# Adaptive layer-norm block with causal attention and squared-ReLU feed-forward

A Trainium2 kernel in Tile, and a series of changes to it. Each change is traced through the code, then its result is given.

The kernel walks 16 stages, each 512 rows of one of 8 batches, and for every stage runs layer norm, causal attention over 16 heads, a second layer norm and a gated feed-forward. Heads are padded to 32 partitions so that four share one tile: row `HD` of `q` carries the negated row maximum and row `HD` of `k` carries a one, while a column of ones in `v` yields the softmax sum. TensorE does all matrix products and transposes into three two-bank `ps` tiles and two one-bank `o` tiles, ScalarE and VectorE evacuate them, ScalarE computes the exponentials, and VectorE and GpSimd do the elementwise work. The `merge` function interleaves `attend` for one stage with `post` of the stage before, `prep` of the stage after and the next `maxima`. Semaphores generated from the recorded tile accesses order the engines, and each tag's slots bound how far the stages run ahead.

## The reference

~~~python
import numpy as np
import jax
import jax.numpy as jnp
def _softmax(x, axis=-1):
    return jax.nn.softmax(x, axis=axis)
def _gelu(x):
    return jax.nn.gelu(x, approximate=True)
def _silu(x):
    return jax.nn.silu(x)
def _sigmoid(x):
    return jax.nn.sigmoid(x)
def _layernorm(x, axis=-1, eps=1e-05):
    m = jnp.mean(x, axis=axis, keepdims=True)
    v = jnp.var(x, axis=axis, keepdims=True)
    return (x - m) / jnp.sqrt(v + eps)
def _scatter_add(tgt, idx, src, axis=0):
    return tgt.at[idx].add(src)
def _segment_sum(src, seg, n):
    return jax.ops.segment_sum(src, seg, n)
kernel_name = 'mk_adaln_d1_jaxref_r4_ba4b26'
def setup_inputs(seed: int=0):
    np.random.seed(seed)
    _w = jnp.asarray
    def _L0_attn_setup():
        import jax, jax.numpy as jnp
        import numpy as np
        NUM_HEADS = 16
        key = jax.random.key(seed)
        k1, k2, k3, k4 = jax.random.split(key, 4)
        B, N, D = (4, 512, 256)
        inputs = jax.random.normal(k1, (B, N, D), dtype=jnp.float32)
        w_in = jax.random.normal(k2, (3 * D, D), dtype=jnp.float32) * D ** (-0.5)
        w_out = jax.random.normal(k3, (D, D), dtype=jnp.float32) * D ** (-0.5)
        b_out = jax.random.normal(k4, (D,), dtype=jnp.float32) * 0.02
        return {'inputs': inputs, 'w_in': w_in, 'w_out': w_out, 'b_out': b_out}
    _L0_attn_in = _L0_attn_setup()
    def _L0_ffn_setup():
        import jax, jax.numpy as jnp
        import numpy as np
        DIM = 256
        def _reference_tuple_inner(x, W_r, W_k, W_v, mu_r, mu_k):
            B, T, C = x.shape
            x_prev = jnp.concatenate([jnp.zeros((B, 1, C), x.dtype), x[:, :-1, :]], axis=1)
            xr = mu_r * x + (1.0 - mu_r) * x_prev
            xk = mu_k * x + (1.0 - mu_k) * x_prev
            r = jax.nn.sigmoid(jnp.einsum('btc,dc->btd', xr, W_r))
            k = jnp.einsum('btc,dc->btd', xk, W_k)
            k_act = jnp.square(jax.nn.relu(k))
            out = r * jnp.einsum('btc,dc->btd', k_act, W_v)
            new_state = x[:, -1, :]
            return (out, new_state)
        key = jax.random.key(seed)
        ks = jax.random.split(key, 6)
        B, T, C = (8, 512, DIM)
        x = jax.random.normal(ks[0], (B, T, C), dtype=jnp.float32)
        s = 1.0 / np.sqrt(C)
        W_r = jax.random.uniform(ks[1], (C, C), jnp.float32, -s, s)
        W_k = jax.random.uniform(ks[2], (C, C), jnp.float32, -s, s)
        W_v = jax.random.uniform(ks[3], (C, C), jnp.float32, -s, s)
        mu_r = jax.random.uniform(ks[4], (C,), jnp.float32)
        mu_k = jax.random.uniform(ks[5], (C,), jnp.float32)
        return {'x': x, 'W_r': W_r, 'W_k': W_k, 'W_v': W_v, 'mu_r': mu_r, 'mu_k': mu_k}
    _L0_ffn_in = _L0_ffn_setup()
    _L0_c = _w((lambda *s: np.random.randn(*s).astype(np.float32) * 0.05)(8, 256))
    _L0_wmod = _w((lambda *s: np.random.randn(*s).astype(np.float32) * 0.05)(256, 6 * 256) * 256 ** (-0.5))
    _d = {'L0_attn_inputs': _L0_attn_in['inputs'], 'L0_attn_w_in': _L0_attn_in['w_in'], 'L0_attn_w_out': _L0_attn_in['w_out'], 'L0_attn_b_out': _L0_attn_in['b_out'], 'L0_ffn_W_r': _L0_ffn_in['W_r'], 'L0_ffn_W_k': _L0_ffn_in['W_k'], 'L0_ffn_W_v': _L0_ffn_in['W_v'], 'L0_ffn_mu_r': _L0_ffn_in['mu_r'], 'L0_ffn_mu_k': _L0_ffn_in['mu_k'], 'L0_c': _L0_c, 'L0_wmod': _L0_wmod}
    _x0 = _d['L0_attn_inputs']
    _d['L0_attn_inputs'] = jax.random.normal(jax.random.fold_in(jax.random.key(seed), 1), (8, 1024, 256), dtype=_x0.dtype)
    del _x0
    return _d
def reference(L0_attn_inputs, L0_attn_w_in, L0_attn_w_out, L0_attn_b_out, L0_ffn_W_r, L0_ffn_W_k, L0_ffn_W_v, L0_ffn_mu_r, L0_ffn_mu_k, L0_c, L0_wmod):
    def _L0_attn_ref(inputs, w_in, w_out, b_out):
        import jax, jax.numpy as jnp
        import numpy as np
        NUM_HEADS = 16
        B, N, D = inputs.shape
        H = NUM_HEADS
        Hd = D // H
        qkv = jnp.einsum('bnd,ed->bne', inputs, w_in)
        q, k, v = jnp.split(qkv, 3, axis=-1)
        q = q.reshape(B, N, H, Hd).transpose(0, 2, 1, 3)
        k = k.reshape(B, N, H, Hd).transpose(0, 2, 1, 3)
        v = v.reshape(B, N, H, Hd).transpose(0, 2, 1, 3)
        scores = jnp.einsum('bhqd,bhkd->bhqk', q, k) * Hd ** (-0.5)
        causal = jnp.triu(jnp.ones((N, N), dtype=bool), k=1)
        scores = jnp.where(causal, -jnp.inf, scores)
        attn = jax.nn.softmax(scores, axis=-1)
        out = jnp.einsum('bhqk,bhkd->bhqd', attn, v)
        out = out.transpose(0, 2, 1, 3).reshape(B, N, D)
        return jnp.einsum('bnd,ed->bne', out, w_out) + b_out
    def _L0_ffn_ref(x, W_r, W_k, W_v, mu_r, mu_k):
        import jax, jax.numpy as jnp
        import numpy as np
        DIM = 256
        def _reference_tuple_inner(x, W_r, W_k, W_v, mu_r, mu_k):
            B, T, C = x.shape
            x_prev = jnp.concatenate([jnp.zeros((B, 1, C), x.dtype), x[:, :-1, :]], axis=1)
            xr = mu_r * x + (1.0 - mu_r) * x_prev
            xk = mu_k * x + (1.0 - mu_k) * x_prev
            r = jax.nn.sigmoid(jnp.einsum('btc,dc->btd', xr, W_r))
            k = jnp.einsum('btc,dc->btd', xk, W_k)
            k_act = jnp.square(jax.nn.relu(k))
            out = r * jnp.einsum('btc,dc->btd', k_act, W_v)
            new_state = x[:, -1, :]
            return (out, new_state)
        return _reference_tuple_inner(x, W_r, W_k, W_v, mu_r, mu_k)[0]
    x = L0_attn_inputs
    mod = (_silu(L0_c) @ L0_wmod).reshape(L0_c.shape[0], 6, 1, -1)
    sa, ca, ga, sb, cb, gb = (mod[:, 0], mod[:, 1], mod[:, 2], mod[:, 3], mod[:, 4], mod[:, 5])
    ga = (2 * (ga >= 0) - 1) * jnp.maximum(jnp.abs(ga), 0.25)
    gb = (2 * (gb >= 0) - 1) * jnp.maximum(jnp.abs(gb), 0.25)
    h = _layernorm(x, axis=-1) * (1 + ca) + sa
    x = x + ga * _L0_attn_ref(h, L0_attn_w_in, L0_attn_w_out, L0_attn_b_out)
    h = _layernorm(x, axis=-1) * (1 + cb) + sb
    x = x + gb * _L0_ffn_ref(h, L0_ffn_W_r, L0_ffn_W_k, L0_ffn_W_v, L0_ffn_mu_r, L0_ffn_mu_k)
    return x
_drawn_inputs = setup_inputs
def setup_inputs(seed=0):
    import zlib
    import numpy as np
    out = dict(_drawn_inputs(seed))
    spreads = {}
    factors = {'L0_attn_b_out': 25.454,
     'L0_ffn_W_r': 8.0,
     'L0_ffn_W_k': 3.02,
     'L0_ffn_W_v': 2.769,
     'L0_ffn_mu_r': 8.0,
     'L0_ffn_mu_k': 5.006}
    for name, (base, spread) in spreads.items():
        noise = np.random.default_rng([zlib.crc32(name.encode()), seed]).standard_normal(out[name].shape)
        drawn = base * np.exp(spread * noise) if base else spread * noise
        out[name] = jnp.asarray(drawn.astype(out[name].dtype))
    for name, factor in factors.items():
        out[name] = (out[name] * factor).astype(out[name].dtype)
    return out
~~~

## The kernel

This version passes the check below.

~~~python
from contextlib import ExitStack
import concourse.bass as bass
import concourse.tile as tile
from concourse import mybir
from concourse.masks import make_causal_mask, make_identity
from concourse._compat import with_exitstack
F32 = mybir.dt.float32
AF = mybir.ActivationFunctionType
ALU = mybir.AluOpType
AX = mybir.AxisListType
PSUM = bass.MemoryType.PSUM
P = 128
B, N, D = 8, 1024, 256
H, HD = 16, 16
DC = D // P
CW = 512
NC = N // CW
NT = CW // P
HG = 4
NG = H // HG
ST = 32
EPS = 1e-5
SCALE = HD**-0.5
MASKED = -1e30
LAG = 2
def merge(main, fill):
    done = 0
    for n, step in enumerate(main):
        step()
        upto = (n + 1) * len(fill) // len(main)
        while done < upto:
            fill[done]()
            done += 1
    for step in fill[done:]:
        step()
def part(steps, n, of):
    return steps[n * len(steps) // of : (n + 1) * len(steps) // of]
@with_exitstack
def adaln_block(
    ctx: ExitStack,
    tc: tile.TileContext,
    x: bass.AP,
    wqk: bass.AP,
    wv: bass.AP,
    wo: bass.AP,
    b_out: bass.AP,
    w_r: bass.AP,
    w_k: bass.AP,
    w_v: bass.AP,
    mu_r: bass.AP,
    mu_k: bass.AP,
    cT: bass.AP,
    wmod: bass.AP,
    out: bass.AP,
):
    nc = tc.nc
    const = ctx.enter_context(tc.tile_pool(name="const", bufs=1))
    sb = ctx.enter_context(tc.tile_pool(name="sb", bufs=1))
    psp = ctx.enter_context(tc.tile_pool(name="psp", bufs=3, space=PSUM))
    pso = ctx.enter_context(tc.tile_pool(name="pso", bufs=2, space=PSUM))
    def ps(name):
        return psp.tile([P, 1024], F32, tag="ps", name=name)
    stages = [(b, c) for b in range(B) for c in range(NC)]
    S = [dict() for _ in stages]
    def load_x(s):
        b, c = stages[s]
        S[s]["x"] = sb.tile([P, NT, D], F32, tag="x", bufs=4, name=f"x{s}")
        nc.sync.dma_start(
            S[s]["x"],
            x[b, c * CW : (c + 1) * CW, :].rearrange("(t p) d -> p t d", p=P),
        )
    load_x(0)
    def load(ap, cols, name):
        t = const.tile([P, DC, cols], F32, tag=name, name=name)
        nc.sync.dma_start(t, ap.rearrange("(c p) e -> p c e", p=P))
        return t
    scT = load(cT, B, "scT")
    wqk_sb = load(wqk, 2 * NG * P, "wqk_sb")
    wv_sb = load(wv, D, "wv_sb")
    wgate = const.tile([P, DC, 2, D], F32, tag="wgate", name="wgate")
    for n, k in enumerate((2, 5)):
        nc.sync.dma_start(
            wgate[:, :, n, :],
            wmod[:, k * D : (k + 1) * D].rearrange("(c p) e -> p c e", p=P),
        )
    wo_sb = load(wo, D, "wo_sb")
    wr_sb = load(w_r, D, "wr_sb")
    wk_sb = load(w_k, D, "wk_sb")
    wfv_sb = load(w_v, D, "wfv_sb")
    mus = const.tile([P, 2, DC], F32, tag="mus", name="mus")
    for n, mu in enumerate((mu_r, mu_k)):
        nc.sync.dma_start(mus[:, n, :], mu.rearrange("(c p) -> p c", p=P))
    b_bc = const.tile([P, D], F32, tag="b_bc", name="b_bc")
    nc.sync.dma_start(b_bc, b_out.partition_broadcast(P))
    ident = const.tile([P, P], F32, tag="ident", name="ident")
    make_identity(nc, ident)
    mask = const.tile([P, P], F32, tag="mask", name="mask")
    make_causal_mask(nc, mask, MASKED)
    k_one = const.tile([P, 1], F32, tag="k_one", name="k_one")
    nc.vector.tensor_reduce(
        k_one,
        ident.rearrange("p (j e) -> p j e", e=ST)[:, :, HD],
        AX.X,
        ALU.add,
    )
    m_half = const.tile([P, NT], F32, tag="m_half", name="m_half")
    nc.gpsimd.memset(m_half, -0.5)
    imus = const.tile([P, 2, DC], F32, tag="imus", name="imus")
    nc.vector.tensor_scalar(imus, mus, -1.0, 1.0, ALU.mult, ALU.add)
    modT = const.tile([P, 4, DC, B], F32, tag="modT", name="modT")
    sg = const.tile([P, DC, B], F32, tag="sg", name="sg")
    nc.scalar.activation(sg, scT, AF.Sigmoid)
    nc.vector.tensor_mul(scT, scT, sg)
    pm = ps("pm")
    for n, k in enumerate((0, 1, 3, 4)):
        wm = sb.tile([P, DC, D], F32, tag="hT", bufs=2, name=f"wm{n}")
        nc.sync.dma_start(
            wm, wmod[:, k * D : (k + 1) * D].rearrange("(c p) e -> p c e", p=P)
        )
        for f in range(DC):
            at = (n * DC + f) * B
            for c in range(DC):
                nc.tensor.matmul(
                    pm[:, at : at + B],
                    wm[:, c, f * P : (f + 1) * P],
                    scT[:, c, :],
                    start=(c == 0),
                    stop=(c == DC - 1),
                )
    nc.vector.tensor_copy(modT.rearrange("p k f b -> p (k f b)"), pm[:, : 4 * DC * B])
    for n in (1, 3):
        nc.vector.tensor_scalar_add(modT[:, n], modT[:, n], 1.0)
    SHIFT_A, SCALE_A, SHIFT_B, SCALE_B = range(4)
    G = [dict() for _ in range(B)]
    def gates(b):
        scb = sb.tile([P, DC, P], F32, tag="scb", name=f"scb{b}")
        nc.gpsimd.tensor_copy(scb, scT[:, :, b : b + 1].to_broadcast([P, DC, P]))
        pg = ps(f"pg{b}")
        for c in range(DC):
            nc.tensor.matmul(
                pg[:, : 2 * D],
                scb[:, c, :],
                wgate[:, c].rearrange("p n e -> p (n e)"),
                start=(c == 0),
                stop=(c == DC - 1),
            )
        both = sb.tile([P, 2, 2 * D], F32, tag="ka", name=f"gates{b}")
        sign, gate = both[:, 0, :], both[:, 1, :]
        nc.vector.tensor_scalar(sign, pg[:, : 2 * D], 0.0, 2.0, ALU.is_ge, ALU.mult)
        nc.scalar.activation(gate, pg[:, : 2 * D], AF.Abs)
        nc.gpsimd.tensor_scalar_max(gate, gate, 0.25)
        nc.vector.scalar_tensor_tensor(gate, sign, -1.0, gate, ALU.add, ALU.mult)
        G[b]["wo"] = sb.tile([P, DC, D], F32, tag="wob", bufs=2, name=f"wob{b}")
        G[b]["wv"] = sb.tile([P, DC, D], F32, tag="wvb", bufs=2, name=f"wvb{b}")
        G[b]["bias"] = sb.tile([P, D], F32, tag="biasb", bufs=2, name=f"biasb{b}")
        for n, (to, of) in enumerate(((G[b]["wo"], wo_sb), (G[b]["wv"], wfv_sb))):
            for c in range(DC):
                nc.gpsimd.tensor_mul(
                    to[:, c, :], of[:, c, :], gate[:, n * D : (n + 1) * D]
                )
        nc.gpsimd.tensor_mul(G[b]["bias"], b_bc, gate[:, :D])
    def layernorm(s, tag):
        xt = S[s]["x"]
        st = sb.tile([P, NT, 6], F32, tag="st", bufs=2, name=f"st{tag}{s}")
        mv = sb.tile([P, NT, 2], F32, tag="mv", bufs=2, name=f"mv{tag}{s}")
        rs = sb.tile([P, NT], F32, tag="rs", bufs=2, name=f"rs{tag}{s}")
        for t in range(NT):
            nc.vector.bn_stats(st[:, t, :], xt[:, t, :])
            nc.vector.bn_aggr(mv[:, t, :], st[:, t, :])
        nc.vector.tensor_scalar_add(rs, mv[:, :, 1], EPS)
        nc.gpsimd.tensor_tensor(rs, rs, m_half, ALU.pow)
        h = sb.tile([P, NT, D], F32, tag="h", bufs=2, name=f"h{tag}{s}")
        for t in range(NT):
            nc.gpsimd.tensor_scalar(
                h[:, t, :],
                xt[:, t, :],
                mv[:, t, 0:1],
                rs[:, t : t + 1],
                ALU.subtract,
                ALU.mult,
            )
        return h
    def transposed(h, to, b, shift, scale, name):
        pt = ps(name)
        for c in range(DC):
            for t in range(NT):
                nc.tensor.transpose(
                    pt[:, c * CW + t * P : c * CW + (t + 1) * P],
                    h[:, t, c * P : (c + 1) * P],
                    ident,
                )
        for c in range(DC):
            nc.scalar.activation(
                to[c],
                pt[:, c * CW : (c + 1) * CW],
                AF.Identity,
                bias=modT[:, shift, c, b : b + 1],
                scale=modT[:, scale, c, b : b + 1],
            )
    def prep(s):
        b, c = stages[s]
        A = S[s]
        def norm():
            A["h"] = layernorm(s, "a")
        def turn():
            A["hT"] = sb.tile([P, DC, CW], F32, tag="hT", bufs=2, name=f"hT{s}")
            to = [A["hT"][:, d, :] for d in range(DC)]
            transposed(A["h"], to, b, SHIFT_A, SCALE_A, f"pta{s}")
        def qk(g):
            pq = ps(f"pq{s}_{g}")
            for n in range(2):
                at = (n * NG + g) * P
                for d in range(DC):
                    nc.tensor.matmul(
                        pq[:, n * CW : (n + 1) * CW],
                        wqk_sb[:, d, at : at + P],
                        A["hT"][:, d, :],
                        start=(d == 0),
                        stop=(d == DC - 1),
                    )
            q = sb.tile([P, CW], F32, tag="q", bufs=2 * NG, name=f"q{s}_{g}")
            k = sb.tile([P, CW], F32, tag="k", bufs=3 * NG, name=f"k{s}_{g}")
            nc.scalar.copy(q, pq[:, :CW])
            nc.scalar.activation(k, pq[:, CW:], AF.Identity, bias=k_one)
            A["q", g], A["k", g] = q, k
        def v():
            pv = ps(f"pv{s}")
            for t in range(NT):
                for d in range(DC):
                    nc.tensor.matmul(
                        pv[:, t * D : (t + 1) * D],
                        A["hT"][:, d, t * P : (t + 1) * P],
                        wv_sb[:, d, :],
                        start=(d == 0),
                        stop=(d == DC - 1),
                    )
            va = sb.tile([P, NT * H, ST], F32, tag="v", bufs=3, name=f"v{s}")
            nc.gpsimd.memset(va[:, :, HD:], 1.0)
            nc.vector.tensor_copy(
                va[:, :, :HD], pv.rearrange("p (a e) -> p a e", e=HD)
            )
            A["v"] = va.rearrange("p (t h) e -> p t h e", h=H)
            if c == 0:
                gates(b)
        def bias():
            for t in range(NT):
                nc.gpsimd.tensor_add(A["x"][:, t, :], A["x"][:, t, :], G[b]["bias"])
        return [norm, turn, *[lambda g=g: qk(g) for g in range(NG)], v, bias]
    def maxima(s, g):
        b, c = stages[s]
        A = S[s]
        U = {}
        def first():
            U["m"] = sb.tile([P, NT, HG, ST], F32, tag="m", bufs=2, name=f"m{s}_{g}")
            nc.gpsimd.memset(U["m"], 0.0)
        def scores(to, j, t, kc, n):
            rows = slice(j * ST, j * ST + HD)
            nc.tensor.matmul(
                to,
                A["q", g][rows, t * P : (t + 1) * P],
                S[s - c + kc]["k", g][rows, :n],
                start=True,
                stop=True,
            )
        def two_heads(t, j0):
            n = (t + 1) * P
            pm = ps(f"pm{s}_{g}_{t}_{j0}").rearrange("p (j k) -> p j k", k=CW)
            for j in range(2):
                scores(pm[:, j, :n], j0 + j, t, 0, n)
            diag = pm[:, :, t * P : n]
            nc.vector.tensor_add(
                diag, diag, mask.unsqueeze(1).to_broadcast([P, 2, P])
            )
            nc.vector.tensor_reduce(
                U["m"][:, t, j0 : j0 + 2, HD], pm[:, :, :n], AX.X, ALU.max, negate=True
            )
        def one_head(t, j):
            n = (t + 1) * P
            pm = ps(f"pm{s}_{g}_{t}_{j}")
            scores(pm[:, :CW], j, t, 0, CW)
            scores(pm[:, CW : CW + n], j, t, 1, n)
            diag = pm[:, CW + t * P : CW + n]
            nc.vector.tensor_add(diag, diag, mask)
            nc.vector.tensor_reduce(
                U["m"][:, t, j, HD : HD + 1], pm[:, : CW + n], AX.X, ALU.max, negate=True
            )
        def put():
            pt = ps(f"pn{s}_{g}")
            for t in range(NT):
                nc.tensor.transpose(
                    pt[:, t * P : (t + 1) * P],
                    U["m"][:, t].rearrange("p j e -> p (j e)"),
                    ident,
                )
            nc.vector.tensor_add(A["q", g], A["q", g], pt[:, :CW])
        if c == 0:
            steps = [
                lambda t=t, j=j: two_heads(t, j) for t in range(NT) for j in (0, 2)
            ]
        else:
            steps = [
                lambda t=t, j=j: one_head(t, j) for t in range(NT) for j in range(HG)
            ]
        return [first, *steps, put]
    def attend(s, g):
        b, c = stages[s]
        A = S[s]
        U = {}
        blocks = [(i, j0) for i in range((c + 1) * NT) for j0 in (0, 2)]
        def weights(i, j0):
            kc, t = divmod(i, NT)
            off = t * P if kc == c else 0
            pw = ps(f"pw{s}_{g}_{i}_{j0}").rearrange("p (j q) -> p j q", q=CW)
            for j in range(2):
                rows = slice((j0 + j) * ST, (j0 + j) * ST + HD + 1)
                nc.tensor.matmul(
                    pw[:, j, off:],
                    S[s - c + kc]["k", g][rows, t * P : (t + 1) * P],
                    A["q", g][rows, off:],
                    start=True,
                    stop=True,
                )
            w = sb.tile([P, 2, CW], F32, tag="w", bufs=5, name=f"w{s}_{g}_{i}_{j0}")
            nc.scalar.activation(w[:, :, off:], pw[:, :, off:], AF.Exp, scale=SCALE)
            if kc == c:
                nc.gpsimd.affine_select(
                    out=w[:, :, off : off + P],
                    in_=w[:, :, off : off + P],
                    pattern=[[0, 2], [1, P]],
                    channel_multiplier=-1,
                    base=0,
                    compare_op=ALU.is_ge,
                    fill=0.0,
                )
            U[i, j0] = w, off
        def values(i, j0):
            w, off = U.pop((i, j0))
            kc, t = divmod(i, NT)
            for j in range(2):
                nc.tensor.matmul(
                    U["o"][(j0 + j) * ST : (j0 + j + 1) * ST, off:],
                    S[s - c + kc]["v"][:, t, g * HG + j0 + j, :],
                    w[:, j, off:],
                    start=(i == 0),
                    stop=(i == (c + 1) * NT - 1),
                )
        def step(n):
            if n == 0:
                U["o"] = pso.tile([P, CW], F32, tag="o", name=f"o{s}_{g}")
                if g == 0:
                    A["o"] = sb.tile([P, NG, CW], F32, tag="o", bufs=2, name=f"os{s}")
            if n < len(blocks):
                weights(*blocks[n])
            if n >= LAG:
                values(*blocks[n - LAG])
            if n == len(blocks) + LAG - 1:
                nc.scalar.copy(A["o"][:, g, :], U["o"])
        return [lambda n=n: step(n) for n in range(len(blocks) + LAG)]
    def post(s):
        b, c = stages[s]
        A = S[s]
        def divide(t0):
            pt = ps(f"pd{s}_{t0}")
            for t in range(2):
                for g in range(NG):
                    at = (t * NG + g) * P
                    nc.tensor.transpose(
                        pt[:, at : at + P],
                        A["o"][:, g, (t0 + t) * P : (t0 + t + 1) * P],
                        ident,
                    )
            if t0 == 0:
                A["on"] = sb.tile([P, NT, D], F32, tag="on", name=f"on{s}")
            heads = pt.rearrange("p (a e) -> p a e", e=ST)
            rc = sb.tile([P, 2 * H], F32, tag="rc", bufs=2, name=f"rc{s}_{t0}")
            nc.vector.reciprocal(rc, heads[:, :, HD])
            nc.vector.tensor_mul(
                A["on"][:, t0 : t0 + 2, :].rearrange("p t (h e) -> p (t h) e", e=HD),
                heads[:, :, :HD],
                rc.unsqueeze(2).to_broadcast([P, 2 * H, HD]),
            )
        def project():
            pt = ps(f"po{s}")
            for d in range(DC):
                for t in range(NT):
                    nc.tensor.transpose(
                        pt[:, d * CW + t * P : d * CW + (t + 1) * P],
                        A["on"][:, t, d * P : (d + 1) * P],
                        ident,
                    )
            oT = sb.tile([P, DC, CW], F32, tag="oT", name=f"oT{s}")
            nc.scalar.copy(oT.rearrange("p d q -> p (d q)"), pt)
            py = ps(f"py{s}")
            rows(py, oT, G[b]["wo"])
            xf = A["x"].rearrange("p t e -> p (t e)")
            nc.vector.tensor_add(xf, xf, py)
        def rows(to, lhs, rhs):
            for t in range(NT):
                for d in range(DC):
                    nc.tensor.matmul(
                        to[:, t * D : (t + 1) * D],
                        lhs[:, d, t * P : (t + 1) * P],
                        rhs[:, d, :],
                        start=(d == 0),
                        stop=(d == DC - 1),
                    )
        def norm():
            A["h2"] = layernorm(s, "b")
        def turn():
            hT = sb.tile([P, DC, CW + 1], F32, tag="h2T", bufs=2, name=f"h2T{s}")
            to = [hT[:, d, 1:] for d in range(DC)]
            transposed(A["h2"], to, b, SHIFT_B, SCALE_B, f"ptb{s}")
            if c == 0:
                nc.gpsimd.memset(hT[:, :, 0:1], 0.0)
            else:
                nc.gpsimd.tensor_copy(hT[:, :, 0:1], S[s - 1]["h2T"][:, :, CW:])
            A["h2T"] = hT
        def mix(n):
            to = sb.tile([P, DC, CW], F32, tag=f"mix{n}", name=f"mix{n}_{s}")
            for d in range(DC):
                nc.gpsimd.tensor_scalar_mul(
                    to[:, d, :], A["h2T"][:, d, :CW], imus[:, n, d : d + 1]
                )
                nc.vector.scalar_tensor_tensor(
                    to[:, d, :],
                    A["h2T"][:, d, 1:],
                    mus[:, n, d : d + 1],
                    to[:, d, :],
                    ALU.mult,
                    ALU.add,
                )
            A["mix", n] = to
        def receptance():
            pr = ps(f"pr{s}")
            rows(pr, A["mix", 0], wr_sb)
            A["r"] = sb.tile([P, NT * D], F32, tag="r", name=f"r{s}")
            nc.scalar.activation(A["r"], pr, AF.Sigmoid)
        def key():
            pk = ps(f"pk{s}")
            for e in range(DC):
                for d in range(DC):
                    nc.tensor.matmul(
                        pk[:, e * CW : (e + 1) * CW],
                        wk_sb[:, d, e * P : (e + 1) * P],
                        A["mix", 1][:, d, :],
                        start=(d == 0),
                        stop=(d == DC - 1),
                    )
            ka = sb.tile([P, DC, CW], F32, tag="ka", name=f"ka{s}")
            nc.scalar.activation(ka.rearrange("p d q -> p (d q)"), pk, AF.Relu)
            for d in range(DC):
                nc.gpsimd.tensor_mul(ka[:, d, :], ka[:, d, :], ka[:, d, :])
            A["ka"] = ka
        def value():
            pv = ps(f"pkv{s}")
            rows(pv, A["ka"], G[b]["wv"])
            nc.vector.tensor_mul(A["r"], A["r"], pv)
            xf = A["x"].rearrange("p t e -> p (t e)")
            nc.gpsimd.tensor_add(xf, xf, A["r"])
            nc.sync.dma_start(
                out[b, c * CW : (c + 1) * CW, :].rearrange("(t p) d -> p t d", p=P),
                A["x"],
            )
        return [
            lambda: divide(0),
            lambda: divide(2),
            project,
            norm,
            turn,
            lambda: mix(0),
            lambda: mix(1),
            receptance,
            key,
            value,
        ]
    last = len(stages) - 1
    for step in [*prep(0), *maxima(0, 0)]:
        step()
    load_x(1)
    for s in range(len(stages)):
        if s + 2 <= last:
            load_x(s + 2)
        before = prep(s + 1) if s < last else []
        after = post(s - 1) if s else []
        for g in range(NG):
            fill = part(after, g, NG)
            if g < NG - 1:
                fill += part(before, g, NG - 1) + maxima(s, g + 1)
            elif s < last:
                fill += maxima(s + 1, 0)
            merge(attend(s, g), fill)
    for step in post(last):
        step()
def kernel(
    L0_attn_inputs,
    L0_attn_w_in,
    L0_attn_w_out,
    L0_attn_b_out,
    L0_ffn_W_r,
    L0_ffn_W_k,
    L0_ffn_W_v,
    L0_ffn_mu_r,
    L0_ffn_mu_k,
    L0_c,
    L0_wmod,
):
    import numpy as np
    import concourse.bacc as bacc
    from concourse.bass_utils import run_bass_kernel_spmd
    w_in = np.asarray(L0_attn_w_in)
    qk = np.zeros((2, H, ST, D), w_in.dtype)
    qk[:, :, :HD] = w_in[: 2 * D].reshape(2, H, HD, D)
    given = {
        "x": L0_attn_inputs,
        "wqk": qk.reshape(2 * H * ST, D).T,
        "wv": w_in[2 * D :].T,
        "wo": np.asarray(L0_attn_w_out).T,
        "b_out": L0_attn_b_out,
        "w_r": np.asarray(L0_ffn_W_r).T,
        "w_k": np.asarray(L0_ffn_W_k).T,
        "w_v": np.asarray(L0_ffn_W_v).T,
        "mu_r": L0_ffn_mu_r,
        "mu_k": L0_ffn_mu_k,
        "cT": np.asarray(L0_c).T,
        "wmod": L0_wmod,
    }
    nc = bacc.Bacc("TRN2", target_bir_lowering=False, num_devices=1)
    arrays, args = {}, []
    for name, a in given.items():
        a = np.ascontiguousarray(a)
        arrays[f"in_{name}"] = a
        args.append(
            nc.dram_tensor(
                f"in_{name}", a.shape, mybir.dt.from_np(a.dtype), kind="ExternalInput"
            ).ap()
        )
    args.append(nc.dram_tensor("out_0", (B, N, D), F32, kind="ExternalOutput").ap())
    with tile.TileContext(nc) as tc:
        adaln_block(tc, *args)
    r = run_bass_kernel_spmd(nc, [arrays], core_ids=[0])
    return r.results[0]["out_0"]
~~~

## The check

Each version is built for the chip and then run in the instruction-level simulator with its race detector on. The run must end, and the outputs must be finite and agree with the reference within bounds. A version can fail by a data race (a PSUM bank conflict among them), a semaphore race, a deadlock, NaN or inf, wrong values, a read of memory that it has not written, or a refusal by the build. The simulator fills memory that was never written with NaN and refuses most reads of bytes that still belong to an earlier tile. Tile gives a tile its slot at its first write; tiles of one tag take their slots in the order in which the code first writes them, while other ready work may be reordered; a deadlock over slots is found when the kernel is built.

## Change 1, to the kernel above

~~~diff
--- before.py
+++ after.py
@@ -144,8 +144,8 @@
                 start=(c == 0),
                 stop=(c == DC - 1),
             )
-        both = sb.tile([P, 2, 2 * D], F32, tag="ka", name=f"gates{b}")
-        sign, gate = both[:, 0, :], both[:, 1, :]
+        sign = sb.tile([P, 2 * D], F32, tag="sign", name=f"sign{b}")
+        gate = sb.tile([P, 2 * D], F32, tag="gate", name=f"gate{b}")
         nc.vector.tensor_scalar(sign, pg[:, : 2 * D], 0.0, 2.0, ALU.is_ge, ALU.mult)
         nc.scalar.activation(gate, pg[:, : 2 * D], AF.Abs)
         nc.gpsimd.tensor_scalar_max(gate, gate, 0.25)
~~~

The change replaces the `both` tile in `gates`, which took the tag `ka`, with two separate tiles, `sign` and `gate`, each under a tag of its own. Two things are to be checked: whether all tags of `const` and `sb`, with `sign` and `gate` added beside `ka`, fit in a partition's usable SBUF, and whether the single slots of `sign` and `gate` are free again before the next call of `gates` writes them.

The `sb` tags sum as follows per partition: `k` and `v` 24 KiB each, `w` 20, `x`, `q` and `o` 16 each, `hT`, `h` and `h2T` 8 each, nine tags including `ka` 4 each, `biasb` 2 and `scb` 1. With 640 bytes for `st`, `mv`, `rs`, `rc` and the extra column of `h2T`, that is 183,936 bytes. `sign` and `gate` add 2,048 bytes each, and `ka` keeps its 4 KiB for `ka{s}`: 188,032 bytes.

The `const` tags take 25,088 bytes. The Trainium skill's page "SBUF — State Buffer" leaves 224 less 16 KiB, or 212,992 bytes, so at most 187,904 remain for `sb`. The pool is at least 128 bytes too large.

`gates` runs once per batch. The last reader of `sign` is `scalar_tensor_tensor`, and of `gate` the `tensor_mul` into `G[b]["bias"]`, both in the same call, so the single slots come free before the next call. The space decides: `sb` cannot be placed and the build stops.

Verdict: the build refuses it.

Result: the version was refused by the build.

~~~text
ValueError: Not enough space for pool "sb" with 183.625 kb per partition, max_allocated=0 in MemoryType.SB. There was 183.34375 kb per partition left
  Pool allocated at kernel.py:58
  line 539, in kernel: adaln_block(tc, *args)
~~~

## Change 2, to the kernel above

~~~diff
--- before.py
+++ after.py
@@ -253,6 +253,10 @@
         def first():
             U["m"] = sb.tile([P, NT, HG, ST], F32, tag="m", bufs=2, name=f"m{s}_{g}")
             nc.gpsimd.memset(U["m"], 0.0)
+            if c:
+                U["before"] = sb.tile(
+                    [P, NT, HG], F32, tag="before", bufs=2, name=f"before{s}_{g}"
+                )
         def scores(to, j, t, kc, n):
             rows = slice(j * ST, j * ST + HD)
             nc.tensor.matmul(
@@ -262,29 +266,24 @@
                 start=True,
                 stop=True,
             )
-        def two_heads(t, j0):
-            n = (t + 1) * P
-            pm = ps(f"pm{s}_{g}_{t}_{j0}").rearrange("p (j k) -> p j k", k=CW)
+        def two_heads(t, j0, kc):
+            n = (t + 1) * P if kc == c else CW
+            pm = ps(f"pm{s}_{g}_{t}_{j0}_{kc}").rearrange("p (j k) -> p j k", k=CW)
             for j in range(2):
-                scores(pm[:, j, :n], j0 + j, t, 0, n)
-            diag = pm[:, :, t * P : n]
-            nc.vector.tensor_add(
-                diag, diag, mask.unsqueeze(1).to_broadcast([P, 2, P])
-            )
-            nc.vector.tensor_reduce(
-                U["m"][:, t, j0 : j0 + 2, HD], pm[:, :, :n], AX.X, ALU.max, negate=True
-            )
-        def one_head(t, j):
-            n = (t + 1) * P
-            pm = ps(f"pm{s}_{g}_{t}_{j}")
-            scores(pm[:, :CW], j, t, 0, CW)
-            scores(pm[:, CW : CW + n], j, t, 1, n)
-            diag = pm[:, CW + t * P : CW + n]
-            nc.vector.tensor_add(diag, diag, mask)
-            nc.vector.tensor_reduce(
-                U["m"][:, t, j, HD : HD + 1], pm[:, : CW + n], AX.X, ALU.max, negate=True
-            )
+                scores(pm[:, j, :n], j0 + j, t, kc, n)
+            if kc == c:
+                diag = pm[:, :, t * P : n]
+                nc.vector.tensor_add(
+                    diag, diag, mask.unsqueeze(1).to_broadcast([P, 2, P])
+                )
+                to = U["m"][:, t, j0 : j0 + 2, HD]
+            else:
+                to = U["before"][:, t, j0 : j0 + 2]
+            nc.vector.tensor_reduce(to, pm[:, :, :n], AX.X, ALU.max, negate=True)
         def put():
+            if c:
+                own = U["m"][:, :, :, HD]
+                nc.vector.tensor_tensor(own, own, U["before"], ALU.min)
             pt = ps(f"pn{s}_{g}")
             for t in range(NT):
                 nc.tensor.transpose(
@@ -293,14 +292,12 @@
                     ident,
                 )
             nc.vector.tensor_add(A["q", g], A["q", g], pt[:, :CW])
-        if c == 0:
-            steps = [
-                lambda t=t, j=j: two_heads(t, j) for t in range(NT) for j in (0, 2)
-            ]
-        else:
-            steps = [
-                lambda t=t, j=j: one_head(t, j) for t in range(NT) for j in range(HG)
-            ]
+        steps = [
+            lambda t=t, j=j, kc=kc: two_heads(t, j, kc)
+            for t in range(NT)
+            for kc in range(c + 1)
+            for j in (0, 2)
+        ]
         return [first, *steps, put]
     def attend(s, g):
         b, c = stages[s]
~~~

The change drops `one_head`, reduces each key chunk separately in `two_heads`, keeps the earlier chunk's negated maxima in a new tile `before`, and merges them in `put`. Two things are to be checked: whether `ALU.min` over `own` and `U["before"]` yields the negated maximum over both chunks, and whether every element of `before` that `put` reads has been written for that `s` and `g`.

`tensor_reduce` with `ALU.max` and `negate=True` stores minus a row's largest score. With `c` = 1, the `kc` = 1 steps put that value for the masked own chunk into `U["m"][:, t, j0 : j0 + 2, HD]`, and the `kc` = 0 steps put it for the 512 earlier keys into `U["before"][:, t, j0 : j0 + 2]`. The smaller of -a and -b is -max(a, b), and `own` lists the same 4 by 4 elements as `before`, so `ALU.min` yields the negated maximum over both chunks.

`before` holds `NT * HG` = 16 elements per partition. Four values of `t` and two of `j` give eight `kc` = 0 steps of two elements each, which is all 16, and `put` comes last in `[first, *steps, put]`. For `c` = 0 it is neither made nor read.

The reduces and the `min` are both Vector instructions. The recorded read-after-write gives the `min` its wait, which the Trainium skill's page "VectorE: DVE Perf Modes" requires even on one engine.

Verdict: it passes the check.

Result: the version passed the check.

## Change 3, on top of change 2

~~~diff
--- before.py
+++ after.py
@@ -171,7 +171,7 @@
         nc.gpsimd.tensor_tensor(rs, rs, m_half, ALU.pow)
         h = sb.tile([P, NT, D], F32, tag="h", bufs=2, name=f"h{tag}{s}")
         for t in range(NT):
-            nc.gpsimd.tensor_scalar(
+            nc.vector.tensor_scalar(
                 h[:, t, :],
                 xt[:, t, :],
                 mv[:, t, 0:1],
@@ -415,7 +415,7 @@
         def mix(n):
             to = sb.tile([P, DC, CW], F32, tag=f"mix{n}", name=f"mix{n}_{s}")
             for d in range(DC):
-                nc.gpsimd.tensor_scalar_mul(
+                nc.vector.tensor_scalar_mul(
                     to[:, d, :], A["h2T"][:, d, :CW], imus[:, n, d : d + 1]
                 )
                 nc.vector.scalar_tensor_tensor(
~~~

The change moves the normalising `tensor_scalar` in `layernorm` and the `tensor_scalar_mul` in `mix` from `nc.gpsimd` to `nc.vector`. Two things are to be checked: whether the Vector `tensor_scalar` reads `rs` only after the `nc.gpsimd` `pow` has written it, and whether `scalar_tensor_tensor` in `mix` sees the finished product in `to` from the Vector instruction just before it.

In `layernorm` the Vector engine writes `rs` with `tensor_scalar_add`, `nc.gpsimd.tensor_tensor(rs, rs, m_half, ALU.pow)` rewrites it, and `nc.vector.tensor_scalar` reads `rs[:, t : t + 1]`. The access to one tile from two engines is recorded as read-after-write, so the Vector instruction waits on the semaphore of the `pow`. By the Trainium skill's "GPSIMD Engine Reference", that completion means all eight cores' writes have landed. The scalars `mv` and `rs` are both F32, and two pointer scalars must share a dtype.

In `mix`, `tensor_scalar_mul` writes `to[:, d, :]`, and `scalar_tensor_tensor` reads that slice next on the same engine. The page "VectorE: DVE Perf Modes" says that program order alone lets such a read be stale. The recorded dependency supplies the semaphore wait, so the finished product is read.

The two SBUF tensor inputs of `scalar_tensor_tensor`, the `h2T` slice and `to`, both start at partition 0, hence in one quadrant. Its output has the pattern of its input `to[:, d, :]`, so each element is replaced only by its own result.

Verdict: it passes the check.

Result: the version passed the check.

## Change 4, to the kernel above

~~~diff
--- before.py
+++ after.py
@@ -370,7 +370,7 @@
                         ident,
                     )
             if t0 == 0:
-                A["on"] = sb.tile([P, NT, D], F32, tag="on", name=f"on{s}")
+                A["on"] = sb.tile([P, NT, D], F32, tag="mix0", name=f"on{s}")
             heads = pt.rearrange("p (a e) -> p a e", e=ST)
             rc = sb.tile([P, 2 * H], F32, tag="rc", bufs=2, name=f"rc{s}_{t0}")
             nc.vector.reciprocal(rc, heads[:, :, HD])
@@ -388,8 +388,10 @@
                         A["on"][:, t, d * P : (d + 1) * P],
                         ident,
                     )
-            oT = sb.tile([P, DC, CW], F32, tag="oT", name=f"oT{s}")
+            oT = sb.tile([P, DC, CW], F32, tag="mix1", name=f"oT{s}")
             nc.scalar.copy(oT.rearrange("p d q -> p (d q)"), pt)
+            for t in range(NT):
+                nc.gpsimd.tensor_add(A["x"][:, t, :], A["x"][:, t, :], G[b]["bias"])
             py = ps(f"py{s}")
             rows(py, oT, G[b]["wo"])
             xf = A["x"].rearrange("p t e -> p (t e)")
~~~

The change gives `on` the tag `mix0` and `oT` the tag `mix1`, and inserts in `project` an addition of `G[b]["bias"]` to `A["x"]`. Two things are to be checked: whether the last reads of `on` and `oT` can finish before `mix` needs those single slots, and whether `G[b]["bias"]` is added to `A["x"]` exactly once per stage over `prep` and `post` together.

`on` and `mix0` tiles are both 4,096 bytes per partition with one slot, and so are `oT` and `mix1`. Within `post` the list runs `divide`, `divide`, `project`, `norm`, `turn`, `mix`, `mix`, `receptance`, `key`, `value`. `on` is last read by the transposes in `project`, and `oT` by `rows(py, oT, G[b]["wo"])`, both ahead of `mix`. The next stage's `on` and `oT` come after `receptance` and `key` have read the mixes. Each slot waits only on earlier work, so sharing is sound.

`prep` ends with `bias`, which adds `G[b]["bias"]` to all four `A["x"][:, t, :]`. `project` now runs the same four additions on the same tile before adding `py`. Every stage therefore gets the bias twice.

The reference adds `ga * b_out` once. `b_out` has a spread of 0.02 × 25.454, about 0.51, and `gate` is at least 0.25 in size, so `x` is off by a spread of at least 0.127. The second `layernorm`, on rows of about unit spread, carries that error into the feed-forward, and the output is wrong.

Verdict: it gives wrong values.

Result: the version gave wrong values.

~~~text
output 0 (8, 1024, 256): relative error 6.664e-02 (under 2e-2 is asked for); farthest at (3, 0, 41): -4.8881378173828125 for -35.508609771728516
~~~

## Change 5, to the kernel above

~~~diff
--- before.py
+++ after.py
@@ -203,7 +203,7 @@
         def norm():
             A["h"] = layernorm(s, "a")
         def turn():
-            A["hT"] = sb.tile([P, DC, CW], F32, tag="hT", bufs=2, name=f"hT{s}")
+            A["hT"] = sb.tile([P, DC, CW], F32, tag="hT", name=f"hT{s}")
             to = [A["hT"][:, d, :] for d in range(DC)]
             transposed(A["h"], to, b, SHIFT_A, SCALE_A, f"pta{s}")
         def qk(g):
@@ -220,8 +220,8 @@
                     )
             q = sb.tile([P, CW], F32, tag="q", bufs=2 * NG, name=f"q{s}_{g}")
             k = sb.tile([P, CW], F32, tag="k", bufs=3 * NG, name=f"k{s}_{g}")
-            nc.scalar.copy(q, pq[:, :CW])
-            nc.scalar.activation(k, pq[:, CW:], AF.Identity, bias=k_one)
+            nc.scalar.mul(q, pq[:, :CW], SCALE)
+            nc.scalar.copy(k, pq[:, CW:])
             A["q", g], A["k", g] = q, k
         def v():
             pv = ps(f"pv{s}")
~~~

The change drops `bufs=2` from `hT` in `turn`, multiplies `q` by `SCALE` as it leaves PSUM, and copies `k` out without the `k_one` bias. Two things are to be checked: whether `SCALE` is applied exactly once to the scores between `qk` and the `AF.Exp` in `weights`, and whether row `HD` of each head in `k` holds the value that the shift written by `put` needs.

`SCALE` is `HD**-0.5`, 0.25. `nc.scalar.mul(q, pq[:, :CW], SCALE)` applies it to `q`, and `weights` applies it again in `AF.Exp` with `scale=SCALE`, so the scores carry 1/16 for 1/4. That is a fault of values. In `kernel`, `qk[:, :, :HD]` fills 16 of each head's 32 rows and leaves row `HD` zero, so the copied `k` holds 0 there. The shift that `put` adds into row `HD` of `q` is multiplied by 0 and lost.

Neither place is reached first. The setup loop makes its `wm` tiles with `tag="hT", bufs=2`, so `hT` has two slots. `sb` is opened with `bufs=1`, and `turn` now asks for `tag="hT"` without `bufs`, which means one.

All tiles of a tag share one set of slots, so its count cannot be 2 and 1. `prep` lists `norm`, `turn`, then the `qk` steps. The clash arises in `turn` of `prep(0)` while the kernel is being built, before `qk` is traced and before any score exists, so the build refuses it.

Verdict: the build refuses it.

Result: the version was refused by the build.

~~~text
AssertionError: In a pool, same tags must have the same bufs, align_bytes and offset, but bufs 1 != 2 or align_bytes 32 != 32 or offset None != None for hT
  line 539, in kernel: adaln_block(tc, *args)
  line 478, in adaln_block: step()
  line 206, in turn: A["hT"] = sb.tile([P, DC, CW], F32, tag="hT", name=f"hT{s}")
~~~
